# A change to a kernel

A Trainium2 kernel in raw Bass. Each change is traced through the code before it is run; then its result is given, and at the end why.

## The reference

~~~python
import numpy as np
import jax
import jax.numpy as jnp
def _softmax(x, axis=-1):
    return jax.nn.softmax(x, axis=axis)
def _gelu(x):
    return jax.nn.gelu(x, approximate=True)
def _silu(x):
    return jax.nn.silu(x)
def _sigmoid(x):
    return jax.nn.sigmoid(x)
def _layernorm(x, axis=-1, eps=1e-05):
    m = jnp.mean(x, axis=axis, keepdims=True)
    v = jnp.var(x, axis=axis, keepdims=True)
    return (x - m) / jnp.sqrt(v + eps)
def _scatter_add(tgt, idx, src, axis=0):
    return tgt.at[idx].add(src)
def _segment_sum(src, seg, n):
    return jax.ops.segment_sum(src, seg, n)
kernel_name = 'mk_adj_ffn_d1_adj_r2_4bbfc5'
def setup_inputs(seed: int=0):
    np.random.seed(seed)
    _w = jnp.asarray
    def _rec_inputs():
        import jax
        import jax.numpy as jnp
        _gk = jax.random.key(seed)
        x = -8.776e-05 + 1 * jax.random.normal(jax.random.fold_in(_gk, 1), (10000, 128), jnp.float32)
        _a = jax.random.bernoulli(jax.random.fold_in(_gk, 2), 0.0016, (10000, 10000))
        _a = jnp.logical_or(_a, jnp.eye(10000, dtype=bool))
        _af = _a.astype(jnp.float32)
        _af = _af * jax.random.uniform(jax.random.fold_in(_gk, 3), (10000, 10000), jnp.float32, 0.05, 1)
        adj = _af
        return (x, adj)
    x, adj = _rec_inputs()
    def _L0_gnn_setup():
        import jax, jax.numpy as jnp
        import numpy as np
        N_USER = 10000
        N_ITEM = 10000
        HID = 128
        key = jax.random.key(seed)
        k1, k2, k3, k4, k5, k6, k7 = jax.random.split(key, 7)
        scale = 1.0 / np.sqrt(HID)
        return {'user_feat': jax.random.normal(k1, (N_USER, HID), dtype=jnp.float32), 'item_feat': jax.random.normal(k2, (N_ITEM, HID), dtype=jnp.float32), 'adj': jax.random.uniform(k3, (N_USER, N_ITEM), dtype=jnp.float32), 'W_item': jax.random.uniform(k4, (HID, HID), dtype=jnp.float32, minval=-scale, maxval=scale), 'b_item': jax.random.uniform(k5, (HID,), dtype=jnp.float32, minval=-scale, maxval=scale), 'W_user': jax.random.uniform(k6, (HID, HID), dtype=jnp.float32, minval=-scale, maxval=scale), 'b_user': jax.random.uniform(k7, (HID,), dtype=jnp.float32, minval=-scale, maxval=scale)}
    _L0_gnn_all = _L0_gnn_setup()
    _L0_gnn_in = {k: v for k, v in _L0_gnn_all.items() if k in ('item_feat', 'W_item', 'b_item', 'W_user', 'b_user')}
    del _L0_gnn_all
    def _L0_ffn_setup():
        import math
        import jax, jax.numpy as jnp
        import numpy as np
        CAPACITY_FACTOR = 1.25
        key = jax.random.key(seed)
        ks = jax.random.split(key, 5)
        B, L, D, F, E = (8, 4096, 128, 512, 8)
        h = jax.random.normal(ks[0], (B, L, D), dtype=jnp.float32)
        gate_w = jax.random.normal(ks[1], (D, E), dtype=jnp.float32) * 0.02
        gate_b = jnp.zeros((E,), dtype=jnp.float32)
        w1 = jax.random.normal(ks[2], (E, D, F), dtype=jnp.float32) * (1.0 / math.sqrt(D))
        b1 = jnp.zeros((E, F), dtype=jnp.float32)
        w2 = jax.random.normal(ks[3], (E, F, D), dtype=jnp.float32) * (1.0 / math.sqrt(F))
        b2 = jnp.zeros((E, D), dtype=jnp.float32)
        return {'h': h, 'gate_w': gate_w, 'gate_b': gate_b, 'w1': w1, 'b1': b1, 'w2': w2, 'b2': b2}
    _L0_ffn_all = _L0_ffn_setup()
    _L0_ffn_in = {k: v for k, v in _L0_ffn_all.items() if k in ('gate_w', 'gate_b', 'w1', 'b1', 'w2', 'b2')}
    del _L0_ffn_all
    return {'x': x, 'adj': adj, 'L0_gnn_item_feat': _L0_gnn_in['item_feat'], 'L0_gnn_W_item': _L0_gnn_in['W_item'], 'L0_gnn_b_item': _L0_gnn_in['b_item'], 'L0_gnn_W_user': _L0_gnn_in['W_user'], 'L0_gnn_b_user': _L0_gnn_in['b_user'], 'L0_ffn_gate_w': _L0_ffn_in['gate_w'], 'L0_ffn_gate_b': _L0_ffn_in['gate_b'], 'L0_ffn_w1': _L0_ffn_in['w1'], 'L0_ffn_b1': _L0_ffn_in['b1'], 'L0_ffn_w2': _L0_ffn_in['w2'], 'L0_ffn_b2': _L0_ffn_in['b2']}
def reference(x, adj, L0_gnn_item_feat, L0_gnn_W_item, L0_gnn_b_item, L0_gnn_W_user, L0_gnn_b_user, L0_ffn_gate_w, L0_ffn_gate_b, L0_ffn_w1, L0_ffn_b1, L0_ffn_w2, L0_ffn_b2):
    import jax
    import jax.numpy as jnp
    def _L0_gnn_ref(user_feat, item_feat, adj, W_item, b_item, W_user, b_user):
        import jax, jax.numpy as jnp
        import numpy as np
        N_USER = 10000
        N_ITEM = 10000
        HID = 128
        h = item_feat @ W_item.T + b_item
        b = user_feat @ W_user.T + b_user
        return jax.nn.relu(adj @ h + b)
    def _L0_ffn_ref(h, gate_w, gate_b, w1, b1, w2, b2):
        import math
        import jax, jax.numpy as jnp
        import numpy as np
        CAPACITY_FACTOR = 1.25
        B, L, D = h.shape
        E = gate_w.shape[1]
        T = B * L
        C = max(1, math.ceil(CAPACITY_FACTOR * T / E))
        x = h.reshape(T, D)
        logits = x @ gate_w + gate_b
        probs = jax.nn.softmax(logits, axis=-1)
        idx = jnp.argmax(probs, axis=-1)
        prb = jnp.take_along_axis(probs, idx[:, None], axis=1)[:, 0]
        one_hot = jax.nn.one_hot(idx, E, dtype=jnp.float32)
        pos = (jnp.cumsum(one_hot, axis=0) * one_hot).sum(-1).astype(jnp.int32) - 1
        kept = pos < C
        pos_safe = jnp.where(kept, pos, C)
        buf = jnp.zeros((E, C, D), dtype=h.dtype).at[idx, pos_safe].set(x, mode='drop')
        hmid = jax.nn.relu(jnp.einsum('ecd,edf->ecf', buf, w1) + b1[:, None, :])
        ybuf = jnp.einsum('ecf,efd->ecd', hmid, w2) + b2[:, None, :]
        pos_g = jnp.minimum(pos, C - 1)
        y_tok = ybuf[idx, pos_g] * (prb * kept)[:, None]
        y = y_tok.reshape(B, L, D)
        y = jnp.nan_to_num(y, nan=0.0, posinf=10000.0, neginf=-10000.0)
        return y
    x = x + _L0_gnn_ref(_layernorm(x, axis=-1), L0_gnn_item_feat, adj, L0_gnn_W_item, L0_gnn_b_item, L0_gnn_W_user, L0_gnn_b_user)
    x = x + _L0_ffn_ref(_layernorm(x, axis=-1)[None], L0_ffn_gate_w, L0_ffn_gate_b, L0_ffn_w1, L0_ffn_b1, L0_ffn_w2, L0_ffn_b2)[0]
    return x
_drawn_inputs = setup_inputs
def setup_inputs(seed=0):
    import zlib
    import numpy as np
    out = dict(_drawn_inputs(seed))
    spreads = {'L0_ffn_gate_b': (0.0, 0.1), 'L0_ffn_b1': (0.0, 0.8), 'L0_ffn_b2': (0.0, 0.797)}
    factors = {}
    for name, (base, spread) in spreads.items():
        noise = np.random.default_rng([zlib.crc32(name.encode()), seed]).standard_normal(out[name].shape)
        drawn = base * np.exp(spread * noise) if base else spread * noise
        out[name] = jnp.asarray(drawn.astype(out[name].dtype))
    for name, factor in factors.items():
        out[name] = (out[name] * factor).astype(out[name].dtype)
    return out
~~~

## The kernel

This version passes the check below. Parts that the changes do not touch are left out, as marked.

~~~python
from contextlib import ExitStack
import concourse.bass as bass
from concourse import mybir
ALU = mybir.AluOpType
ACT = mybir.ActivationFunctionType
AX = mybir.AxisListType
# ... lines 7 to 12 stand in the diff
TILES = 4
TP = 125
BLOCK = TILES * TP
BLOCKS = USERS // BLOCK
FULL = ITEMS // 128
REM = ITEMS - FULL * 128
CHUNKS = FULL + 1
SIZES = [7, 6, 7, 6, 7, 6, 7, 6, 7, 6, 7, 7]
GROUPS = len(SIZES)
FIRST = [sum(SIZES[:g]) for g in range(GROUPS)]
GMAX = max(SIZES)
RAW = 3
SPLIT = 2
# ... lines 26 to 29 left out
FF = 512
FC = FF // 128
CAP = -(-5 * USERS // (4 * EXPERTS))
SLOT_P = 98
UNIT = 4 * SLOT_P
UNITS_E = -(-CAP // UNIT)
SLOTS_E = UNITS_E * UNIT
# ... lines 37 to 42 stand in the diff
BEYOND = 1.0e6
EPS = 1e-5
CLIP = 1.0e4
W2 = FC * HID + FC + 1
COLS = {}
_at = 0
for _name, _n in (("ident", 128), ("tri", TP), ("rev", TILES * EXPERTS), ("tok", 2 * TILES), ("w_item", HID),
# ... lines 50 to 54 left out
def build(nc, adj_m, adj_r, items_t, x, consts, w1, w2, rec_d, out):
    ctx = ExitStack()
    with ctx:
        def sb(name, shape, dt=F32):
            return ctx.enter_context(nc.sbuf_tensor(name, shape, dt))
        def sem(name):
            return ctx.enter_context(nc.semaphore(name))
# ... lines 62 to 65 left out
        ident = const("ident")
# ... lines 67 to 69 left out
        a_hi = sb("a_hi", [128, SPLIT, GMAX * BLOCK], F32R)
        a_lo = sb("a_lo", [128, SPLIT, GMAX * BLOCK], F32R)
# ... lines 72 to 77 left out
        sum_a = sb("sum_a", [128, BLOCK])
        gnn = sb("gnn", [128, BLOCK])
        rec = sb("rec", [TP, TILES, REC])
        x2 = sb("x2", [TP, TILES, HID])
        x2T = sb("x2T", [128, BLOCK])
        zeros = sb("zeros", [128, 2 * REC])
        ones = sb("ones", [TP, TP])
# ... lines 85 to 90 stand in the diff
        xrs = sb("xrs", [TP, TILES])
# ... lines 92 to 98 stand in the diff
        ex = sb("ex", [TP, TILES, EXPERTS])
        exs = sb("exs", [TP, TILES])
        wmask = sb("wmask", [TP, TILES, EXPERTS])
# ... lines 102 to 110 left out
        tok = sb("tok", [TP, 2, TILES])
# ... lines 112 to 114 left out
        wb1 = early[:, 0:2 * FF].rearrange("p (r n) -> p r n", r=2)
# ... lines 116 to 118 left out
        def tail(rows, ring, *shape):
            n = 1
            for s in shape:
                n *= s
            a = tail_at[0]
            tail_at[0] += ring * n
            assert tail_at[0] <= RAW * GMAX * BLOCK
            v = rawf[0:rows, a:a + ring * n]
            if len(shape) == 1:
                return v.rearrange("p (r a) -> p r a", r=ring)
            return v.rearrange("p (r a b) -> p r a b", r=ring, a=shape[0])
# ... lines 130 to 143 stand in the diff
        ps_count = bank[7][0:TP, 0:EXPERTS]
        ps_h = [ps_h0, ps_h1]
        ps_mid, ps_in, ps_y, ps_out = bank[0:4], bank[4], bank[5], bank[6]
        consts_loaded = sem("consts_loaded")
# ... lines 148 to 153 stand in the diff
        h_product = sem("h_product")
        h_biased = sem("h_biased")
# ... lines 156 to 184 left out
        pool_x1_chain = sem("pool_x1_chain")
        weights_loaded = [sem(f"weights_loaded{i}") for i in range(2)]
# ... lines 187 to 199 stand in the diff
        toki_ready = sem("toki_ready")
        sent = [sem(f"sent{i}") for i in range(2)]
        class Chain:
# ... lines 203 to 210 left out
            def link(self, ins):
                self.did(ins)
                self.eng.wait_ge(self.s, self.base + self.n)
        def blocks(eng, body):
            body(0)
            with eng.Fori(1, BLOCKS) as b:
                body(b)
        def steps(eng, step):
            for k in range(BODY):
                step(0, k, k)
# ... lines 221 to 227 stand in the diff
        def group_cols(g):
            return SIZES[g] * BLOCK
        def loads(b, g):
            extra = 1 if g % RAW == (GROUPS - 1) % RAW else 0
            return (b * (PER_RAW + extra) + g // RAW + 1 + (1 if g == GROUPS - 1 else 0)) * 16
        def wait_on_dve(dve, s, n):
            dve.wait_ge(s, n)
            nc.vector.memset(carrier_dve[:, :], 0.0)
        def wait_on_pool(pool, s, n, cell=0):
            pool.wait_ge(s, n)
            return nc.gpsimd.tensor_tensor(carrier_pool[:, cell:cell + 1], ones[:, 0:1], ones[:, 0:1], ALU.add)
        block = ctx.enter_context(nc.Block())
        @block.sync
        def _(sp):
            x_rows = x.rearrange("(r j) d -> r (j d)", j=TILES)
            parts = ((0, 112), (112, TP))
            def load_items(g):
                if g >= 2:
                    sp.wait_ge(h_product, g - 1)
                a = FIRST[g] * 128
                b = min(a + SIZES[g] * 128, ITEMS)
                sp.dma_start(items[:, g % 2, 0:b - a], items_t[:, a:b]).then_inc(items_loaded[g % 2], 16)
            def load_x(b):
                for lo, hi in parts:
                    sp.dma_start(xb[lo:hi, :, :].rearrange("p j d -> p (j d)"),
                                 x_rows[bass.ds(b * TP + lo, hi - lo), :]).then_inc(x_loaded, 16)
            def body(b):
                first = isinstance(b, int)
                for g in range(GROUPS):
                    if first and g + 1 < GROUPS:
                        load_items(g + 1)
                    if not first or g >= RAW:
                        sp.wait_ge(lo_ready, b * GROUPS + g - RAW + 1)
                    last = g == GROUPS - 1
                    n = (SIZES[g] - last) * BLOCK
                    a = FIRST[g] * BLOCK
                    adj_b = adj_m[b] if first else adj_m[bass.ds(b, 1), :, :].rearrange("o p n -> (o p) n")
                    sp.dma_start(raw[:, g % RAW, 0:n], adj_b[:, a:a + n],
                                 max_dma_last_dim=16384).then_inc(raw_loaded[g % RAW], 16)
                    if last:
                        rem_b = adj_r[b] if first else adj_r[bass.ds(b, 1), :, :].rearrange("o p n -> (o p) n")
# ... lines 269 to 275 stand in the diff
            load_items(0)
            blocks(sp, body)
            def load_weights(e, slot_, wait):
                if wait:
                    sp.wait_ge(yT_ready, (e - 1) * UNITS_E)
                w1_e = w1[bass.ds(e, 1), :, :].rearrange("o p n -> (o p) n")
                w2_e = w2[bass.ds(e, 1), :, :].rearrange("o p n -> (o p) n")
                sp.dma_start(wb1[:, slot_, :], w1_e).then_inc(weights_loaded[slot_], 16)
                sp.dma_start(wb2[:, slot_, :], w2_e).then_inc(weights_loaded[slot_], 16)
# ... lines 285 to 297 stand in the diff
                for k in range(BODY):
# ... lines 299 to 305 stand in the diff
        def _(act):
            act.wait_ge(zeros_set, 1)
            act.wait_ge(consts_loaded, 16)
            def h_high(g):
                act.wait_ge(h_biased, g + 1)
                a, n = FIRST[g] * HID, SIZES[g] * HID
                m = n - HID if g == GROUPS - 1 else n
                last = nc.scalar.copy(h_hi[:, a:a + m], h_raw[:, 0:m])
                if m < n:
                    last = nc.scalar.copy(h_hi[0:REM, a + m:a + n], h_raw[0:REM, m:n])
                last.then_inc(h_hi_ready, 1)
            def high(b, g):
                act.wait_ge(raw_loaded[g % RAW], loads(b, g))
                if not isinstance(b, int) or g >= SPLIT:
                    act.wait_ge(multiplied, b * GROUPS + g - SPLIT + 1)
                m = group_cols(g)
                nc.scalar.copy(a_hi[:, g % SPLIT, 0:m], raw[:, g % RAW, 0:m]).then_inc(hi_ready, 1)
            def take_a(b):
                act.wait_ge(multiplied, b * GROUPS + HALF)
                if not isinstance(b, int):
                    act.wait_ge(gnn_ready, b)
                nc.scalar.activation(sum_a[:, :], acc_a[:, 0:BLOCK], ACT.Identity,
                                     bias=const("b_user")).then_inc(a_taken, 1)
            def normalize_x(b):
# ... lines 330 to 332 left out
                for j in range(TILES):
                    last = nc.scalar.activation(xl[:, j, :], xb[:, j, :], ACT.Identity,
                                                scale=xrs[:, j:j + 1], bias=xnb[:, j:j + 1])
                last.then_inc(xl_ready, 1)
            def take_xl(b):
                act.wait_ge(xl_turned, b + 1)
                if not isinstance(b, int):
                    act.wait_ge(multiplied, b * GROUPS)
                nc.scalar.copy(xlT[:, :], ps_x[:, 0:BLOCK]).then_inc(xlT_ready, 1)
            def normalize_x1(n):
                act.wait_ge(norm_ready, n + 1)
                for j in range(TILES):
                    last = nc.scalar.activation(x2[:, j, :], rec[:, j, 0:HID], ACT.Identity,
                                                scale=rec[:, j, C_RSTD:C_RSTD + 1],
                                                bias=rec[:, j, C_NB:C_NB + 1])
                last.then_inc(x2_ready, 1)
            def take_x2(n):
                act.wait_ge(x2_turned, n + 1)
                nc.scalar.copy(x2T[:, :], ps_x[:, 0:BLOCK]).then_inc(x2T_ready, 1)
            def exps(n):
                act.wait_ge(shifted, n + 1)
                nc.scalar.activation(ex[:, :, :], lgm[:, :, :], ACT.Exp).then_inc(exp_done, 1)
            def body(b):
                first = isinstance(b, int)
                for g in range(GROUPS):
                    high(b, g)
                    if first and g + 1 < GROUPS:
                        h_high(g + 1)
                    if first and g == 3:
                        act.dma_start(rec_d.rearrange("(p a r) c -> p a (r c)", p=128, r=2),
# ... lines 363 to 369 stand in the diff
            normalize_x1(BLOCKS - 1)
            take_x2(BLOCKS - 1)
            exps(BLOCKS - 1)
            def bias_of(k, lag, col):
                return wb2[:, (k - lag) // UNITS_E % 2, FC * HID + col:FC * HID + col + 1]
# ... lines 375 to 397 stand in the diff
            v = nc.vector
            chain = Chain(dve, dve_chain, 21)
            rev = const("rev", TP).rearrange("p (j e) -> p j e", j=TILES)
            gate_b = const("gate_b", TP).rearrange("p (j e) -> p j e", j=TILES)
            def each(t):
                return t[:, :].unsqueeze(2).broadcast_to([TP, TILES, EXPERTS])
            def h_bias(g):
                dve.wait_ge(h_product, g + 1)
                if g >= 1:
                    dve.wait_ge(h_lo_ready, g)
                n = SIZES[g]
                m = n - 1 if g == GROUPS - 1 else n
                for c0, c1 in ((0, 4), (4, m)):
                    last = v.tensor_tensor(
                        h_raw[:, c0 * HID:c1 * HID].rearrange("p (c d) -> p c d", d=HID),
                        ps_h[c0 // 4][:, 0:(c1 - c0) * HID].rearrange("p (c d) -> p c d", d=HID),
                        const("b_item").unsqueeze(1).broadcast_to([128, c1 - c0, HID]), ALU.add)
                if m < n:
                    last = v.tensor_tensor(h_raw[0:REM, m * HID:n * HID],
                                           ps_h[1][0:REM, (m - 4) * HID:(n - 4) * HID],
                                           const("b_item", REM), ALU.add)
                last.then_inc(h_biased, 1)
            def h_low(g):
# ... lines 421 to 423 left out
                last = v.tensor_tensor(h_lo[:, a:a + m], h_raw[:, 0:m], h_hi[:, a:a + m].bitcast(F32), ALU.subtract)
                if m < n:
                    last = v.tensor_tensor(h_lo[0:REM, a + m:a + n], h_raw[0:REM, m:n],
                                           h_hi[0:REM, a + m:a + n].bitcast(F32), ALU.subtract)
                last.then_inc(h_lo_ready, 1)
            def low(b, g):
                dve.wait_ge(hi_ready, b * GROUPS + g + 1)
                m = group_cols(g)
                v.tensor_tensor(a_lo[:, g % SPLIT, 0:m], raw[:, g % RAW, 0:m],
                                a_hi[:, g % SPLIT, 0:m].bitcast(F32), ALU.subtract).then_inc(lo_ready, 1)
            def x_statistics(b):
# ... lines 435 to 439 left out
                last.then_inc(x_stats, 1)
            def sum_gnn(n):
                dve.wait_ge(multiplied, (n + 1) * GROUPS)
                dve.wait_ge(a_taken, n + 1)
                v.tensor_tensor(gnn[:, :], acc_b[:, 0:BLOCK], sum_a[:, :], ALU.add).then_inc(gnn_ready, 1)
            def add_x(n):
                chain.round(n)
                dve.wait_ge(gnn_turned, n + 1)
                dve.wait_ge(rec_free, n + 1)
                v.scalar_tensor_tensor(out=rec[:, :, 0:HID],
                                       in0=ps_gnn[0:TP, :].rearrange("p (j d) -> p j d", j=TILES), scalar=0.0,
                                       in1=xb[:, :, :], op0=ALU.max, op1=ALU.add).then_inc(x1_ready, 1)
                dve.wait_ge(x1_ready, n + 1)
                for j in range(TILES):
                    last = v.bn_stats(st[:, j, :], rec[:, j, 0:HID])
                last.then_inc(stats_ready, 1)
            def choose(n):
# ... lines 457 to 460 left out
                v.tensor_tensor(lgm[:, :, :], lg[:, :, :], each(mx), ALU.subtract).then_inc(shifted, 1)
# ... lines 462 to 469 left out
                v.tensor_tensor(run[:, 3, :], run[:, 2, :], oh[:, 3, :], ALU.add).then_inc(run_ready, 1)
            def assign(n):
                dve.wait_ge(count_done, n + 1)
                dve.wait_ge(run_ready, n + 1)
                chain.link(v.tensor_tensor(place[:, :, :], run[:, :, :],
                                           ps_count.unsqueeze(1).broadcast_to([TP, TILES, EXPERTS]), ALU.add))
                chain.link(v.tensor_tensor(placed[:, :, :], place[:, :, :], oh[:, :, :], ALU.mult))
                chain.link(v.tensor_reduce(pos1[:, :], placed[:, :, :], AX.X, ALU.add))
                chain.did(v.tensor_scalar(over[:, :], pos1[:, :], float(CAP), None, ALU.is_gt))
                chain.did(v.tensor_scalar(base[:, :], best[:, :], -float(SLOTS_E), float(SLOTS - 1),
                                          ALU.mult, ALU.add))
# ... lines 481 to 487 stand in the diff
                chain.link(v.reciprocal(rec[:, :, C_GATE:C_GATE + 1], exs[:, :].unsqueeze(2)))
                chain.did(v.scalar_tensor_tensor(out=kept_out[:, :], in0=drop[:, :], scalar=-BEYOND,
                                                 in1=tok[:, 1, :], op0=ALU.mult, op1=ALU.add))
                v.scalar_tensor_tensor(out=slot[:, :], in0=drop[:, :], scalar=BEYOND,
                                       in1=slotf[:, :], op0=ALU.mult, op1=ALU.add).then_inc(slots_ready, 1)
            def body(b):
                first = isinstance(b, int)
                for g in range(GROUPS):
                    if first and g + 1 < GROUPS:
                        h_bias(g + 1)
                    low(b, g)
# ... lines 499 to 505 stand in the diff
            v.memset(rec[:, :, :], 0.0).then_inc(rec_free, 1)
            v.memset(ones[:, :], 1.0).then_inc(set_up, 1)
# ... lines 508 to 516 stand in the diff
            for stage in (sum_gnn, add_x, choose, assign):
# ... lines 518 to 554 stand in the diff
            p = nc.gpsimd
            def norm(sums, w, rstd, nb, chain, done):
# ... lines 557 to 559 left out
                chain.did(p.tensor_tensor(total, sums[:, :, 1:2], sums[:, :, 4:5], ALU.add))
                chain.did(p.tensor_tensor(diff, sums[:, :, 1:2], sums[:, :, 4:5], ALU.subtract))
# ... lines 562 to 568 left out
                p.tensor_tensor(nb, total, rstd, ALU.mult).then_inc(done, 1)
# ... lines 570 to 577 left out
            def norm_x1(n):
                x1_chain.round(n)
                pool.wait_ge(stats_ready, n + 1)
                norm(st, w, rec[:, :, C_RSTD:C_RSTD + 1], rec[:, :, C_NB:C_NB + 1], x1_chain, norm_ready)
            def scatter(n):
                wait_on_pool(pool, slots_ready, n + 1)
                for j in range(TILES):
# ... lines 585 to 618 stand in the diff
            def h_chunks(g):
                pe.wait_ge(items_loaded[g % 2], 16 * (g // 2 + 1))
                if g >= 1:
                    pe.wait_ge(h_biased, g)
                for c in range(SIZES[g]):
                    m = REM if FIRST[g] + c == FULL else 128
                    last = nc.tensor.matmul(ps_h[c // 4][0:m, (c % 4) * HID:(c % 4 + 1) * HID],
                                            items[:, g % 2, c * 128:c * 128 + m], const("w_item"),
                                            start=True, stop=True)
                last.then_inc(h_product, 1)
            def group(b, g):
                first = isinstance(b, int)
# ... lines 631 to 638 left out
                pe.wait_ge(hi_ready, b * GROUPS + g + 1)
                for part in range(2):
                    if part:
                        pe.wait_ge(lo_ready, b * GROUPS + g + 1)
# ... lines 643 to 652 left out
                last.then_inc(multiplied, 1)
            def turn_x(b):
# ... lines 655 to 657 left out
                for j in range(TILES):
                    last = nc.tensor.transpose(ps_x[:, j * TP:(j + 1) * TP], xl[:, j, :], ident[0:TP, 0:TP])
                last.then_inc(xl_turned, 1)
# ... lines 661 to 663 left out
            def turn_gnn(n):
                pe.wait_ge(gnn_ready, n + 1)
                for j in range(TILES):
                    last = nc.tensor.transpose(ps_gnn[0:TP, j * HID:(j + 1) * HID], gnn[:, j * TP:(j + 1) * TP],
                                               ident)
                last.then_inc(gnn_turned, 1)
            def turn_x2(n):
                pe.wait_ge(x2_ready, n + 1)
                pe.wait_ge(xlT_ready, n + 1)
                for j in range(TILES):
                    last = nc.tensor.transpose(ps_x[:, j * TP:(j + 1) * TP], x2[:, j, :], ident[0:TP, 0:TP])
                last.then_inc(x2_turned, 1)
            def logits(n):
                pe.wait_ge(x2T_ready, n + 1)
                for j in range(TILES):
                    last = nc.tensor.matmul(ps_logit[:, j, :], x2T[:, j * TP:(j + 1) * TP], const("gate_w"),
                                            start=True, stop=True)
                last.then_inc(logits_done, 1)
            def count(n):
                pe.wait_ge(run_ready, n + 1)
                nc.tensor.matmul(ps_count, const("tri", TP), run[:, 3, :], start=True, stop=False)
                nc.tensor.matmul(ps_count, ones[:, :], counts[:, :], start=False, stop=True).then_inc(count_done, 1)
            def body(b):
                first = isinstance(b, int)
                for g in range(GROUPS):
                    if first and g + 1 < GROUPS:
# ... lines 690 to 738 stand in the diff
           L0_ffn_gate_w, L0_ffn_gate_b, L0_ffn_w1, L0_ffn_b1, L0_ffn_w2, L0_ffn_b2):
    import numpy as np
    import concourse.bacc as bacc
    from concourse.bass_utils import run_bass_kernel_spmd
    adj_t = np.asarray(adj).reshape(BLOCKS, TP, TILES, ITEMS).transpose(0, 3, 2, 1)
# ... lines 744 to 755 left out
    tok = q[:, None] * TILES + np.arange(TILES)[None, :] - BLOCK
# ... lines 757 to 783 left out
~~~

## The check

Each version is built for the chip and then run in the instruction-level simulator with its race detector on. The run must end, and the outputs must be finite and agree with the reference within bounds. A version can fail by a data race, a semaphore race, a deadlock, NaN or inf, wrong values, a read of memory that it has not written, or a refusal by the build. The simulator fills memory that was never written with NaN and refuses most reads of bytes that still belong to an earlier tile.

## Change 1, to the kernel above

~~~diff
--- before.py
+++ after.py
@@ -7,6 +7,7 @@
 F32 = mybir.dt.float32
 F32R = mybir.dt.float32r
 U32 = mybir.dt.uint32
+I32 = mybir.dt.int32
 HID = 128
 USERS = 10000
 ITEMS = 10000
@@ -37,6 +38,7 @@
 SLOTS = EXPERTS * SLOTS_E
 UNITS = EXPERTS * UNITS_E
 BODY = 2 * UNITS_E
+LAG_IN, LAG_MID, LAG_Y, LAG_OUT = 1, 2, 3, 5
 REC = 132
 C_GATE, C_RSTD, C_NB, C_TOK = 128, 129, 130, 131
 NO_TOKEN = 16384
@@ -85,6 +87,7 @@
         counts = sb("counts", [TP, EXPERTS])
         neghalf = sb("neghalf", [TP, TILES])
         quarters = sb("quarters", [TP, TILES])
+        no_token = sb("no_token", [SLOT_P, 4], I32)
         st = sb("st", [TP, TILES, 6])
         xst = sb("xst", [TP, TILES, 6])
         xw = sb("xw", [TP, TILES, 6])
@@ -92,7 +95,7 @@
         xnb = sb("xnb", [TP, TILES])
         carrier_dve = sb("carrier_dve", [1, 1])
         w = sb("w", [TP, TILES, 6])
-        carrier_pool = sb("carrier_pool", [TP, 3])
+        carrier_pool = sb("carrier_pool", [TP, 2])
         lg = sb("lg", [TP, TILES, EXPERTS])
         lgm = sb("lgm", [TP, TILES, EXPERTS])
         mx = sb("mx", [TP, TILES])
@@ -130,14 +133,15 @@
         hm = tail(128, 2, FC, UNIT)
         recq = tail(SLOT_P, BODY, 4, REC)
         x2q = tail(SLOT_P, 2, 4, HID)
-        x2qT = [t[:, 0:UNIT] for t in (sum_a, gnn)]
+        x2q_hi, x2q_lo = (t[:, 0, 0:2 * UNIT].rearrange("p (r n) -> p r n", r=2) for t in (a_hi, a_lo))
+        w1_hi, w1_lo = (t[:, 1, 0:2 * FF].rearrange("p (r n) -> p r n", r=2) for t in (a_hi, a_lo))
         yT = [t[:, 0:UNIT] for t in (x2T, xlT)]
-        y = tail(SLOT_P, 2, 4, HID)
+        y = tail(SLOT_P, 1, 4, HID)
         ypos = xb[0:SLOT_P, :, :].rearrange("p j d -> p (j d)").unsqueeze(1)
         yneg = xl[0:SLOT_P, :, :].rearrange("p j d -> p (j d)").unsqueeze(1)
         ymask = x2[0:SLOT_P, :, :].rearrange("p j d -> p (j d)").unsqueeze(1)
         yout = tail(SLOT_P, 2, 4, HID)
-        toki = sb("toki", [SLOT_P, BODY, 4], U32)
+        toki = sb("toki", [SLOT_P, BODY, 4], I32)
         bank = [ctx.enter_context(nc.psum_tensor(f"bank{i}", [128, 512], F32)) for i in range(8)]
         acc_a, acc_b, ps_gnn, ps_x, ps_g, ps_h0, ps_h1 = bank[:7]
         ps_logit = ps_g[0:TP, 0:TILES * EXPERTS].rearrange("p (j e) -> p j e", j=TILES)
@@ -148,6 +152,7 @@
         zeros_set = sem("zeros_set")
         cleared = sem("cleared")
         scattered = sem("scattered")
+        passed_on = sem("passed_on")
         rec_free = sem("rec_free")
         set_up = sem("set_up")
         items_loaded = [sem(f"items_loaded{i}") for i in range(2)]
@@ -187,13 +192,15 @@
         recq_loaded = [sem(f"recq_loaded{i}") for i in range(BODY)]
         x2q_ready = sem("x2q_ready")
         x2q_turned = sem("x2q_turned")
-        x2qT_ready = sem("x2qT_ready")
+        x2q_hi_ready = sem("x2q_hi_ready")
+        x2q_lo_ready = sem("x2q_lo_ready")
+        w1_hi_ready = sem("w1_hi_ready")
+        w1_lo_ready = sem("w1_lo_ready")
         mid_done = sem("mid_done")
         hm_ready = sem("hm_ready")
         y_done = sem("y_done")
         yT_ready = sem("yT_ready")
         y_turned = sem("y_turned")
-        y_ready = sem("y_ready")
         yout_ready = sem("yout_ready")
         y_gated = sem("y_gated")
         y_parts = sem("y_parts")
@@ -221,7 +228,7 @@
             with eng.Fori(1, UNITS // BODY) as i:
                 for k in range(BODY):
                     step(i, k, None)
-            for s in range(UNITS, UNITS + 3):
+            for s in range(UNITS, UNITS + LAG_OUT):
                 step(s // BODY, s % BODY, s)
         def has(at, lag):
             return at is None or 0 <= at - lag < UNITS
@@ -269,7 +276,7 @@
                         sp.dma_start(raw[0:REM, g % RAW, n:n + BLOCK], rem_b).then_inc(raw_loaded[g % RAW], 16)
                     if first and g == 3:
                         load_x(b)
-                    if not first and g == 6:
+                    if not first and g == 5:
                         sp.wait_ge(x1_ready, b)
                         load_x(b)
             sp.dma_start(cst[:, :], consts).then_inc(consts_loaded, 16)
@@ -285,13 +292,14 @@
             rec_units = rec_d.rearrange("(r j) c -> r (j c)", j=4)
             def load_rec(q, k, wait):
                 if wait:
+                    sp.wait_ge(toki_ready, q - BODY + 1)
                     sp.wait_ge(yout_ready, q - BODY + 1)
                 sp.dma_start(recq[:, k, :, :].rearrange("p j c -> p (j c)"),
                              rec_units[bass.ds(q * SLOT_P, SLOT_P), :]).then_inc(recq_loaded[k], 16)
             sp.wait_ge(h_lo_ready, GROUPS)
             load_weights(0, 0, False)
             load_weights(1, 1, False)
-            sp.wait_ge(rec_free, BLOCKS + 1)
+            sp.wait_ge(scattered, BLOCKS * TILES * 16)
             for k in range(BODY):
                 load_rec(k, k, False)
             with sp.Fori(1, UNITS // BODY) as i:
@@ -299,7 +307,7 @@
                     if k % UNITS_E == 2:
                         load_weights(i * 2 + k // UNITS_E, k // UNITS_E, True)
                     load_rec(i * BODY + k, k, True)
-            sp.wait_ge(scattered, BLOCKS * TILES * 32)
+            sp.wait_ge(passed_on, BLOCKS * TILES * 16)
             for k in range(2):
                 sp.wait_ge(sent[k], UNITS // 2 * 64)
         @block.scalar
@@ -363,7 +371,7 @@
                                       zeros[:, :].unsqueeze(1).broadcast_to([128, SLOTS // 256, 2 * REC])
                                       ).then_inc(cleared, 16)
                     if not first:
-                        {5: normalize_x1, 7: take_x2, 10: exps}.get(g, lambda n: None)(b - 1)
+                        {4: normalize_x1, 5: take_x2, 8: exps}.get(g, lambda n: None)(b - 1)
                     {8: normalize_x, 9: take_a, 10: take_xl}.get(g, lambda b: None)(b)
             h_high(0)
             blocks(act, body)
@@ -375,23 +383,38 @@
             def step(i, k, at):
                 s = i * BODY + k
                 if has(at, 0):
-                    act.wait_ge(x2q_turned, s + 1)
+                    act.wait_ge(recq_loaded[k], (i + 1) * 16)
                     if at is None or at >= 2:
-                        act.wait_ge(mid_done, (s - 1) * FC)
-                    nc.scalar.copy(x2qT[k % 2], ps_in[:, 0:UNIT]).then_inc(x2qT_ready, 1)
-                if has(at, 1):
-                    if at is None or at - 1 >= 2:
-                        act.wait_ge(y_done, s - 2)
+                        act.wait_ge(x2q_turned, s - 1)
+                    for j in range(4):
+                        last = nc.scalar.activation(x2q[:, k % 2, j, :], recq[:, k, j, 0:HID], ACT.Identity,
+                                                    scale=recq[:, k, j, C_RSTD:C_RSTD + 1],
+                                                    bias=recq[:, k, j, C_NB:C_NB + 1])
+                    last.then_inc(x2q_ready, 1)
+                    if k % UNITS_E == 0:
+                        e = i * 2 + k // UNITS_E
+                        act.wait_ge(weights_loaded[k // UNITS_E], (i + 1) * 32)
+                        if at is None:
+                            act.wait_ge(mid_done, (e - 1) * (UNITS_E * FC))
+                        nc.scalar.copy(w1_hi[:, k // UNITS_E, :], wb1[:, k // UNITS_E, :]).then_inc(w1_hi_ready, 1)
+                if has(at, LAG_IN):
+                    act.wait_ge(x2q_turned, s)
+                    if at is None or at - LAG_IN >= 2:
+                        act.wait_ge(mid_done, (s - 2) * FC)
+                    nc.scalar.copy(x2q_hi[:, (k - LAG_IN) % 2, :], ps_in[:, 0:UNIT]).then_inc(x2q_hi_ready, 1)
+                if has(at, LAG_MID):
+                    if at is None or at - LAG_MID >= 2:
+                        act.wait_ge(y_done, s - 3)
                     for f in range(FC):
-                        act.wait_ge(mid_done, (s - 1) * FC + f + 1)
-                        nc.scalar.activation(hm[:, (k - 1) % 2, f, :], ps_mid[f][:, 0:UNIT], ACT.Relu,
-                                             bias=bias_of(k, 1, f)).then_inc(hm_ready, 1)
-                if has(at, 2):
-                    act.wait_ge(y_done, s - 1)
-                    if at is None or at - 2 >= 2:
-                        act.wait_ge(y_turned, s - 3)
-                    nc.scalar.activation(yT[k % 2], ps_y[:, 0:UNIT], ACT.Identity,
-                                         bias=bias_of(k, 2, FC)).then_inc(yT_ready, 1)
+                        act.wait_ge(mid_done, (s - 2) * FC + f + 1)
+                        nc.scalar.activation(hm[:, (k - LAG_MID) % 2, f, :], ps_mid[f][:, 0:UNIT], ACT.Relu,
+                                             bias=bias_of(k, LAG_MID, f)).then_inc(hm_ready, 1)
+                if has(at, LAG_Y):
+                    act.wait_ge(y_done, s - 2)
+                    if at is None or at - LAG_Y >= 2:
+                        act.wait_ge(y_turned, s - 4)
+                    nc.scalar.activation(yT[(k - LAG_Y) % 2], ps_y[:, 0:UNIT], ACT.Identity,
+                                         bias=bias_of(k, LAG_Y, FC)).then_inc(yT_ready, 1)
             steps(act, step)
         @block.vector
         def _(dve):
@@ -481,7 +504,7 @@
                 chain.did(v.tensor_tensor(counts[:, :], counts[:, :], run[:, 3, :], ALU.add))
                 dve.wait_ge(exp_done, n + 1)
                 chain.did(v.tensor_reduce(exs[:, :], ex[:, :, :], AX.X, ALU.add))
-                chain.link(v.tensor_copy(rec[:, :, C_TOK:C_TOK + 1], tok[:, 0, :].unsqueeze(2)))
+                chain.link(v.tensor_copy(rec[:, :, C_TOK:C_TOK + 1].bitcast(I32), tok[:, 0, :].unsqueeze(2)))
                 chain.did(v.scalar_tensor_tensor(out=drop[:, :], in0=pos1[:, :], scalar=0.5, in1=over[:, :],
                                                  op0=ALU.is_lt, op1=ALU.max))
                 chain.did(v.tensor_tensor(slotf[:, :], base[:, :], pos1[:, :], ALU.add))
@@ -499,7 +522,7 @@
                     if first and g + 1 < GROUPS:
                         h_low(g + 1)
                     if not first:
-                        {1: sum_gnn, 3: add_x, 9: choose, 11: assign}.get(g, lambda n: None)(b - 1)
+                        {1: sum_gnn, 2: add_x, 7: choose, 9: assign}.get(g, lambda n: None)(b - 1)
                     if g == 6:
                         x_statistics(b)
             v.memset(zeros[:, :], 0.0).then_inc(zeros_set, 1)
@@ -508,9 +531,10 @@
             v.memset(counts[:, :], 0.0).then_inc(set_up, 1)
             v.memset(neghalf[:, :], -0.5).then_inc(set_up, 1)
             v.memset(quarters[:, :], 0.25).then_inc(set_up, 1)
+            v.memset(no_token[:, :], NO_TOKEN).then_inc(set_up, 1)
             dve.wait_ge(consts_loaded, 16)
             v.tensor_copy(tok[:, :, :].rearrange("p a j -> p (a j)"), const("tok", TP)).then_inc(set_up, 1)
-            dve.wait_ge(set_up, 5)
+            dve.wait_ge(set_up, 6)
             h_bias(0)
             h_low(0)
             blocks(dve, body)
@@ -518,37 +542,40 @@
                 stage(BLOCKS - 1)
             def step(i, k, at):
                 s = i * BODY + k
-                if has(at, 0):
-                    dve.wait_ge(recq_loaded[k], (i + 1) * 16)
-                    if at is None or at >= 2:
-                        dve.wait_ge(x2q_turned, s - 1)
-                    for j in range(4):
-                        last = v.tensor_scalar(x2q[:, k % 2, j, :], recq[:, k, j, 0:HID],
-                                               recq[:, k, j, C_RSTD:C_RSTD + 1], recq[:, k, j, C_NB:C_NB + 1],
-                                               ALU.mult, ALU.add)
-                    last.then_inc(x2q_ready, 1)
-                    if at is None:
-                        dve.wait_ge(sent[k % 2], (i * (BODY // 2) + k // 2 - 3) * 64)
-                    v.tensor_scalar(toki[:, k, :].unsqueeze(2), recq[:, k, :, C_TOK:C_TOK + 1],
-                                    float(NO_TOKEN), None, ALU.add).then_inc(toki_ready, 1)
-                if has(at, 3):
-                    u, r = (k - 3) % 2, (k - 3) % BODY
-                    dve.wait_ge(y_turned, s - 2)
-                    if at is None or at - 3 >= 2:
-                        dve.wait_ge(yout_ready, s - 4)
-                    yf = y[:, u, :, :].rearrange("p j d -> p (j d)")
-                    v.tensor_tensor(y[:, u, :, :], ps_out[0:SLOT_P, :].rearrange("p (j d) -> p j d", j=4),
+                if has(at, 0) and k % UNITS_E == 0:
+                    e = k // UNITS_E
+                    dve.wait_ge(w1_hi_ready, i * 2 + e + 1)
+                    v.tensor_tensor(w1_lo[:, e, :], wb1[:, e, :], w1_hi[:, e, :].bitcast(F32),
+                                    ALU.subtract).then_inc(w1_lo_ready, 1)
+                if has(at, LAG_IN):
+                    u = (k - LAG_IN) % 2
+                    dve.wait_ge(x2q_hi_ready, s)
+                    v.tensor_tensor(x2q_lo[:, u, :], ps_in[:, 0:UNIT], x2q_hi[:, u, :].bitcast(F32),
+                                    ALU.subtract).then_inc(x2q_lo_ready, 1)
+                if has(at, LAG_OUT):
+                    u, r = (k - LAG_OUT) % 2, (k - LAG_OUT) % BODY
+                    n = s - LAG_OUT
+                    dve.wait_ge(y_turned, n + 1)
+                    yf = y[:, 0, :, :].rearrange("p j d -> p (j d)")
+                    if at is None or at > LAG_OUT:
+                        dve.wait_ge(yout_ready, n)
+                    v.tensor_tensor(y[:, 0, :, :], ps_out[0:SLOT_P, :].rearrange("p (j d) -> p j d", j=4),
                                     recq[:, r, :, C_GATE:C_GATE + 1].broadcast_to([SLOT_P, 4, HID]),
                                     ALU.mult).then_inc(y_gated, 1)
-                    dve.wait_ge(y_gated, s - 2)
+                    dve.wait_ge(y_gated, n + 1)
                     v.tensor_scalar(ypos[:, 0, :], yf, 0.0, CLIP, ALU.max, ALU.min)
                     v.tensor_scalar(yneg[:, 0, :], yf, 0.0, -CLIP, ALU.min, ALU.max)
                     v.tensor_scalar(ymask[:, 0, :].bitcast(U32), yf, 0.0, 0.0, ALU.mult,
                                     ALU.not_equal).then_inc(y_parts, 1)
-                    dve.wait_ge(y_parts, (s - 3) * 2 + 1)
+                    dve.wait_ge(y_parts, n * 3 + 1)
                     v.tensor_tensor(ypos[:, 0, :], ypos[:, 0, :], yneg[:, 0, :], ALU.add).then_inc(y_parts, 1)
-                    wait_on_dve(dve, y_parts, (s - 2) * 2)
-                    v.copy_predicated(yf, ymask[:, 0, :].bitcast(U32), ypos[:, 0, :]).then_inc(y_ready, 1)
+                    wait_on_dve(dve, y_parts, n * 3 + 2)
+                    v.copy_predicated(yf, ymask[:, 0, :].bitcast(U32), ypos[:, 0, :]).then_inc(y_parts, 1)
+                    dve.wait_ge(y_parts, n * 3 + 3)
+                    if at is None or at - LAG_OUT >= 2:
+                        dve.wait_ge(sent[u], (i * (BODY // 2) + (k - LAG_OUT) // 2) * 64)
+                    v.tensor_tensor(yout[:, u, :, :], y[:, 0, :, :], recq[:, r, :, 0:HID],
+                                    ALU.add).then_inc(yout_ready, 1)
             steps(dve, step)
         @block.gpsimd
         def _(pool):
@@ -585,34 +612,39 @@
                     p.indirect_dma_start(rec_d, bass.IndirectOffsetOnAxis(ap=slot[:, j:j + 1], axis=0),
                                          rec[:, j, :], None, bounds_check=SLOTS - 1,
                                          oob_is_err=False).then_inc(scattered, 16)
+                for j in range(TILES):
                     p.indirect_dma_start(out, bass.IndirectOffsetOnAxis(ap=kept_out[:, j:j + 1], axis=0),
                                          rec[:, j, 0:HID], None, bounds_check=USERS - 1,
-                                         oob_is_err=False).then_inc(scattered, 16)
-                wait_on_pool(pool, scattered, (n + 1) * (TILES * 32), 1).then_inc(rec_free, 1)
-            pool.wait_ge(set_up, 5)
+                                         oob_is_err=False).then_inc(passed_on, 16)
+            def sent_off(n):
+                pool.wait_ge(passed_on, (n + 1) * (TILES * 16))
+                wait_on_pool(pool, scattered, (n + 1) * (TILES * 16), 1).then_inc(rec_free, 1)
+            pool.wait_ge(set_up, 6)
             norm_x(0)
             pool.wait_ge(cleared, 16)
             with pool.Fori(1, BLOCKS) as b:
                 norm_x1(b - 1)
                 norm_x(b)
                 scatter(b - 1)
+                sent_off(b - 1)
             norm_x1(BLOCKS - 1)
             scatter(BLOCKS - 1)
             def step(i, k, at):
-                s = i * BODY + k
-                if has(at, 3):
-                    u, r = (k - 3) % 2, (k - 3) % BODY
-                    pool.wait_ge(y_ready, s - 2)
-                    if at is None or at - 3 >= 2:
-                        pool.wait_ge(sent[u], (i * (BODY // 2) + (k - 3) // 2) * 64)
-                    p.tensor_tensor(yout[:, u, :, :], y[:, u, :, :], recq[:, r, :, 0:HID],
-                                    ALU.add).then_inc(yout_ready, 1)
-                    pool.wait_ge(toki_ready, s - 2)
-                    wait_on_pool(pool, yout_ready, s - 2, 2)
+                n = i * BODY + (k - LAG_OUT)
+                if has(at, LAG_OUT):
+                    pool.wait_ge(toki_ready, n + 1)
+                    pool.wait_ge(yout_ready, n + 1)
+                if has(at, LAG_OUT - 1):
+                    r = (k - LAG_OUT + 1) % BODY
+                    pool.wait_ge(recq_loaded[r], (i + (k - LAG_OUT + 1) // BODY + 1) * 16)
+                    p.tensor_tensor(toki[:, r, :].unsqueeze(2), recq[:, r, :, C_TOK:C_TOK + 1].bitcast(I32),
+                                    no_token[:, :].unsqueeze(2), ALU.add).then_inc(toki_ready, 1)
+                if has(at, LAG_OUT):
                     for j in range(4):
-                        p.indirect_dma_start(out, bass.IndirectOffsetOnAxis(ap=toki[:, r, j:j + 1], axis=0),
-                                             yout[:, u, j, :], None, bounds_check=USERS - 1,
-                                             oob_is_err=False).then_inc(sent[u], 16)
+                        p.indirect_dma_start(out, bass.IndirectOffsetOnAxis(
+                            ap=toki[:, (k - LAG_OUT) % BODY, j:j + 1].bitcast(U32), axis=0),
+                            yout[:, (k - LAG_OUT) % 2, j, :], None, bounds_check=USERS - 1,
+                            oob_is_err=False).then_inc(sent[(k - LAG_OUT) % 2], 16)
             steps(pool, step)
         @block.tensor
         def _(pe):
@@ -690,49 +722,54 @@
                         h_chunks(g + 1)
                     group(b, g)
                     if not first:
-                        {1: turn_gnn, 5: turn_x2, 7: logits, 9: count}.get(g, lambda n: None)(b - 1)
+                        {1: turn_gnn, 4: turn_x2, 5: logits, 7: count}.get(g, lambda n: None)(b - 1)
                     {8: turn_x, 10: users}.get(g, lambda b: None)(b)
             pe.wait_ge(consts_loaded, 16)
-            pe.wait_ge(set_up, 5)
+            pe.wait_ge(set_up, 6)
             h_chunks(0)
             blocks(pe, body)
             for stage in (turn_gnn, turn_x2, logits, count):
                 stage(BLOCKS - 1)
             def step(i, k, at):
                 s = i * BODY + k
-                if has(at, 0):
-                    pe.wait_ge(x2q_ready, s + 1)
-                    if at is None or at >= 1:
-                        pe.wait_ge(x2qT_ready, s)
+                if has(at, LAG_IN):
+                    pe.wait_ge(x2q_ready, s)
+                    if at is None or at > LAG_IN:
+                        pe.wait_ge(x2q_lo_ready, s - 1)
                     for j in range(4):
-                        last = nc.tensor.transpose(ps_in[:, j * SLOT_P:(j + 1) * SLOT_P], x2q[:, k % 2, j, :],
-                                                   ident[0:SLOT_P, 0:SLOT_P])
+                        last = nc.tensor.transpose(ps_in[:, j * SLOT_P:(j + 1) * SLOT_P],
+                                                   x2q[:, (k - LAG_IN) % 2, j, :], ident[0:SLOT_P, 0:SLOT_P])
                     last.then_inc(x2q_turned, 1)
-                if has(at, 3):
-                    pe.wait_ge(yT_ready, s - 2)
-                    if at is None or at >= 4:
-                        pe.wait_ge(y_gated, s - 3)
+                if has(at, LAG_OUT):
+                    pe.wait_ge(yT_ready, s - LAG_OUT + 1)
+                    if at is None or at > LAG_OUT:
+                        pe.wait_ge(y_gated, s - LAG_OUT)
                     for j in range(4):
                         last = nc.tensor.transpose(ps_out[0:SLOT_P, j * HID:(j + 1) * HID],
-                                                   yT[(k - 3) % 2][:, j * SLOT_P:(j + 1) * SLOT_P], ident)
+                                                   yT[(k - LAG_OUT) % 2][:, j * SLOT_P:(j + 1) * SLOT_P], ident)
                     last.then_inc(y_turned, 1)
-                if has(at, 1):
-                    w = (k - 1) // UNITS_E % 2
-                    pe.wait_ge(weights_loaded[w], (i + (k - 1) // BODY + 1) * 32)
-                    pe.wait_ge(x2qT_ready, s)
+                if has(at, LAG_MID):
+                    w, u = (k - LAG_MID) // UNITS_E % 2, (k - LAG_MID) % 2
+                    pe.wait_ge(w1_lo_ready, i * 2 + (k - LAG_MID) // UNITS_E + 1)
+                    pe.wait_ge(x2q_lo_ready, s - 1)
                     for f in range(FC):
-                        if at is None or at >= 2:
-                            pe.wait_ge(hm_ready, (s - 2) * FC + f + 1)
-                        nc.tensor.matmul(ps_mid[f][:, 0:UNIT], wb1[:, w, f * 128:(f + 1) * 128],
-                                         x2qT[(k - 1) % 2], start=True, stop=True).then_inc(mid_done, 1)
-                if has(at, 2):
-                    w = (k - 2) // UNITS_E % 2
-                    pe.wait_ge(hm_ready, (s - 1) * FC)
-                    if at is None or at >= 3:
-                        pe.wait_ge(yT_ready, s - 2)
+                        if at is None or at > LAG_MID:
+                            pe.wait_ge(hm_ready, (s - 3) * FC + f + 1)
+                        cols = slice(f * 128, (f + 1) * 128)
+                        mid = ps_mid[f][:, 0:UNIT]
+                        nc.tensor.matmul(mid, w1_hi[:, w, cols], x2q_hi[:, u, :], start=True, stop=False)
+                        nc.tensor.matmul(mid, w1_lo[:, w, cols], x2q_hi[:, u, :], start=False, stop=False)
+                        nc.tensor.matmul(mid, w1_hi[:, w, cols], x2q_lo[:, u, :], start=False,
+                                         stop=True).then_inc(mid_done, 1)
+                if has(at, LAG_Y):
+                    w = (k - LAG_Y) // UNITS_E % 2
+                    pe.wait_ge(weights_loaded[w], (i + (k - LAG_Y) // BODY + 1) * 32)
+                    pe.wait_ge(hm_ready, (s - 2) * FC)
+                    if at is None or at > LAG_Y:
+                        pe.wait_ge(yT_ready, s - 3)
                     for f in range(FC):
                         last = nc.tensor.matmul(ps_y[:, 0:UNIT], wb2[:, w, f * HID:(f + 1) * HID],
-                                                hm[:, (k - 2) % 2, f, :], start=(f == 0), stop=(f == FC - 1))
+                                                hm[:, (k - LAG_Y) % 2, f, :], start=(f == 0), stop=(f == FC - 1))
                     last.then_inc(y_done, 1)
             steps(pe, step)
 def kernel(x, adj, L0_gnn_item_feat, L0_gnn_W_item, L0_gnn_b_item, L0_gnn_W_user, L0_gnn_b_user,
~~~

### Trace

1. The diff in order.
 - Adds `I32`, lags 1/2/3/5 and `no_token`; `carrier_pool` shrinks to 2 columns.
 - `x2q_hi/lo` and `w1_hi/lo` become views of `a_hi`/`a_lo`; `y` has one slot; `toki` is I32.
 - Semaphores: `passed_on`, `x2q_hi/lo_ready` and `w1_hi/lo_ready` come in; `x2qT_ready` and `y_ready` go.
 - SP: `load_x` at g 5; `load_rec` also waits `toki_ready`; first record load waits `scattered`; the end waits `passed_on`.
 - ACT: earlier stages; normalises `x2q`, copies high parts.
 - DVE: earlier stages, integer token, low parts, final sum.
 - Pool: two scatter loops, `sent_off`, integer `toki`, DMAs.
 - PE: earlier stages, three-product first layer, new lags.

2. Constants. With 8 experts CAP = 1563, UNIT = 392, UNITS_E = 4, UNITS = 32, BODY = 8. The tail runs s = 32 to 36; at 36 the lag-5 unit is 31. The head, at = 0 to 7, covers every first-use exemption.

3. New views. Is `a_hi` still being read when ACT writes `w1_hi` at s = 0? `sum_gnn(19)` waits `multiplied` 240, and through `gnn_ready`, `x1_ready`, `stats_ready`, `norm_ready` ACT has passed `normalize_x1(19)`. DVE itself waited 240 before writing `a_lo`. Slot 0 uses 784 and slot 1 uses 1024 of 3500 columns, so the halves are disjoint. Both operands of each new matmul are F32R, written by ACT or DVE under that type.

4. Earlier stages, block b, n = b-1. `add_x` after `low(b,2)` waits `gnn_turned`, which PE gives after group 1, and `rec_free` b, from the previous Pool trip. SP at g 5 first needs `lo_ready` 12b+3, that is `low(b,2)`, then `x1_ready` b. ACT's `normalize_x1` at 4 precedes PE's `turn_x2` after group 4. `take_x2` follows `high(b,5)`, and `logits` follows group 5. `high(b,7)` needs groups through 5 only, so `choose` after `low(b,7)` can run; `count` after group 7 takes `run_ready`; `exps` at 8 takes `shifted`; `assign` at 9 takes `exp_done`. No cycle appears.

5. `set_up` increments: ones, counts, neghalf, quarters, no_token, tok. Six, matching the printed waits.

6. Scatter. Trip b waits `passed_on` 64b and `scattered` 64b before `rec_free`; that protects `rec`. The last block has no `sent_off`. Can its `out` writes meet the unit writes? SP waits 20*4*16 = 1280 on `scattered` before reading `rec_d`, which covers the record path. For `out`, `kept_out` selects by `drop` and `slot` by the opposite sense, so a token's row is written by one path. `rec` is not rewritten later. The printed code also leaves the eight indirect writes of one scatter unordered among themselves. SP's final wait covers completion.

7. Input pipeline. PE step s turns unit s-1, after `x2q_ready` s and `x2q_lo_ready` s-1, so both readers of `ps_in` are past unit s-2. ACT copies high after `x2q_turned` s; DVE reads after `x2q_hi_ready` s, so the two do not share the bank at once. Overwriting slot of unit s-3 waits `mid_done` 4(s-2), whose products include the low read. For `x2q`, ACT waits `x2q_turned` s-1: unit s-2 turned.

8. Weights. At s = 8 ACT needs `weights_loaded[0]` 64; SP sends e = 2 after `yT_ready` 4, an ACT act of step 6, and after records 8 and 9, which need `yout_ready` 2 (DVE step 6). `w1_hi` slot 0 waits `mid_done` 16, units 0 to 3. At s = 12 it waits 32, units 0 to 7, done at PE step 9. PE at s = 9 serves unit 7: (1-2)//4 = -1, wait 2, slot 1. All agree.

9. Later layers. `ps_mid[f]` for unit s-2 waits the relu of unit s-3. `hm` slot of unit s-4 waits `y_done` s-3. `ps_y` waits `yT_ready` s-3. `yT` slot of unit s-5 waits `y_turned` s-4, which PE issues first in its step. Each accumulation group has its own bank with one start, so no other start clears it.

10. Output. `y_parts` gets three per unit: mask, sum, predicated copy; waits 3n+1, 3n+2, 3n+3 fit. One `y` slot is held by `yout_ready` n. `sent`: s = 11 is unit 6, value (4-1)*64 = 192, units 0, 2, 4; s = 8 is unit 3, value 64, unit 1. Both right.

11. `toki` lost its direct `sent` wait. Does unit 8 overwrite unit 0's offsets in flight? At s = 12 Pool waits `yout_ready` 8, including unit 6, whose DVE work waited for units 0, 2, 4 to be sent. Closed. `load_rec` waits `toki_ready` and `yout_ready`, so `recq` is free of its last readers.

12. Pool waits. The former carrier is gone; in ordinary steps the `toki` add follows the waits. At s = 36 the DMA follows two waits directly. SP does the same before its DMAs; the Trainium skill has any semaphore wait happen on the issuing sequencer before dispatch, so the DMA stays ordered.

13. Integer token. An empty slot is 0, plus 16384, out of range; a real token must be stored as token minus 16384. As fp32 that negative bit pattern is a NaN. Does anything compute with it? ACT reads columns 0 to 127, 129 and 130, DVE reads 0 to 128, Pool reads 129 and, as I32, 131, and `out` takes 0 to 127. Only DMAs carry the column as F32, as bytes. On GPSIMD, the Trainium skill states that a 32-bit integer add with equal dtypes is exact. A finiteness check on DMA data would be the remaining danger.

14. Forecast. No counted order breaks and no lag forms a cycle. The riskiest access is the `toki` rewrite, closed by `yout_ready` n+1 behind `sent`. The NaN-patterned token column in fp32 DMAs and the bare final wait leave some doubt. A pass is expected.

Verdict before the run: it passes the check (chance of passing: 64 in 100).

### Result

The version produced NaN or inf.

~~~text
NonfiniteError: rec has 125 nan elements, 0.7575757575757576%
~~~

## Trying a fix

Step 13 named this danger. The 125 nan elements are 0.7575757575757576% of one `rec[:, j, :]` source, 125 by 132: its `C_TOK` column of negative integers. A repair can supply finite bits before either DMA; shifting the token at its write covers `rec_d` and `recq` too.

~~~diff
--- before.py
+++ after.py
@@ -43,4 +43,5 @@
 C_GATE, C_RSTD, C_NB, C_TOK = 128, 129, 130, 131
 NO_TOKEN = 16384
+TOKEN_BIAS = 12582912
 BEYOND = 1.0e6
 EPS = 1e-5
@@ -505,5 +506,6 @@
                 dve.wait_ge(exp_done, n + 1)
                 chain.did(v.tensor_reduce(exs[:, :], ex[:, :, :], AX.X, ALU.add))
-                chain.link(v.tensor_copy(rec[:, :, C_TOK:C_TOK + 1].bitcast(I32), tok[:, 0, :].unsqueeze(2)))
+                chain.link(v.tensor_scalar(rec[:, :, C_TOK:C_TOK + 1].bitcast(I32), tok[:, 0, :].unsqueeze(2),
+                                           float(NO_TOKEN - TOKEN_BIAS), None, ALU.add))
                 chain.did(v.scalar_tensor_tensor(out=drop[:, :], in0=pos1[:, :], scalar=0.5, in1=over[:, :],
                                                  op0=ALU.is_lt, op1=ALU.max))
@@ -532,5 +534,5 @@
             v.memset(neghalf[:, :], -0.5).then_inc(set_up, 1)
             v.memset(quarters[:, :], 0.25).then_inc(set_up, 1)
-            v.memset(no_token[:, :], NO_TOKEN).then_inc(set_up, 1)
+            v.memset(no_token[:, :], TOKEN_BIAS).then_inc(set_up, 1)
             dve.wait_ge(consts_loaded, 16)
             v.tensor_copy(tok[:, :, :].rearrange("p a j -> p (a j)"), const("tok", TP)).then_inc(set_up, 1)
~~~

The stored integer becomes token minus 12582912, whose bits run from 0xFF400000 to 0xFF40270F: finite in fp32. All magnitudes stay below 2^24, so DVE's sum is exact, and the Pool add restores the token. An empty slot gives 12582912, beyond `USERS - 1`. No space or count changes. What remains is a later fault that the stop hid, such as the bare waits before the indirect DMAs or the ordering of the last writes to `out`. Chance of passing: 77 in 100.

The patched version passed the check.

The run confirms that finite bits in `C_TOK` clear the failure and that the biased token is restored; it was not run on a chip. The cause's "either DMA" is loose: of `scatter`'s two, only the one to `rec_d` carries the column, as the one to `out` takes `rec[:, j, 0:HID]`. The patch satisfies the check: the NaN pattern is no longer stored. By the code it repairs nothing that a chip would compute wrongly, since the offsets that Pool recovers are the same for every token and an empty slot stays out of range. No order or overlap changes, and Pool's integer add stays.

## Why change 1 failed

The deciding rule is the printed check's: NaN fails a version, and the message counts it in `rec`, an intermediate buffer. Before the change the column held fp32 values, finite by construction.

By the code and the Trainium skill only the checker objects. A DMA without a cast copies bytes, no printed compute reads the column as fp32, and the skill calls GPSIMD's same-dtype 32-bit add exact. Not run on a chip.

The trace in hindsight. Step 13 reached the fault and left it open. It asked whether anything computes with the NaN pattern, and answered "Only DMAs carry the column as F32, as bytes". It named a finiteness check on DMA data as "the remaining danger", but did not hold that against the printed check. Step 14 then reduced its "finiteness check on DMA data" to "some doubt" and wrongly called the `toki` rewrite the riskiest access. Step 9 also errs in saying that PE issues the `y_turned` transposes first in its step: the printed code issues the `LAG_IN` transposes before them, which does no harm here.

The printed text pointed to it. The check lists NaN or inf as a failure of its own beside the finite outputs, `rec` is F32, and the scatter passes all 132 columns with no bitcast. Every real token yields the pattern, so the first scatter meets it on every schedule.

Step 14's "bare final wait", the one at s = 36 in step 12, was the other doubt. The patched version keeps it unchanged and passed. Step 5's count of six and step 10's sums, recounted, hold.

To carry over. When a change stores integers by bitcast in an fp32 buffer, work out the bit patterns (small negative int32 values are fp32 NaNs) and look for every later access under the fp32 type, DMAs included, if the check forbids NaN on the way.
